# A change to a kernel

A Trainium2 kernel in raw Bass. Each change is traced through the code before it is run; then its result is given, and at the end why.

## The inputs

From the reference program:

~~~python
kernel_name = 'mk_sandwich_d4_jaxref_r8_0198a7'
~~~

The reference program's inputs, by name, type and shape:

~~~text
L0_attn_x: float32 [8, 256, 128]
L0_attn_w_q: float32 [128, 1024]
L0_attn_w_k: float32 [128, 1024]
L0_attn_w_v: float32 [128, 2048]
L0_attn_w_a: float32 [128, 16]
L0_attn_w_b: float32 [128, 16]
L0_attn_w_g: float32 [128, 2048]
L0_attn_w_out: float32 [2048, 128]
L0_attn_A_log: float32 [16]
L0_attn_dt_bias: float32 [16]
L0_attn_conv_q: float32 [1024, 4]
L0_attn_conv_k: float32 [1024, 4]
L0_attn_conv_v: float32 [2048, 4]
L0_attn_norm_w: float32 [128]
L0_ffn_wqkv: float32 [2, 128, 1536]
L0_ffn_q_scale: float32 [2, 64]
L0_ffn_k_scale: float32 [2, 64]
L0_ffn_wo: float32 [2, 512, 128]
L0_ffn_ln_g: float32 [2, 128]
L0_ffn_ln_b: float32 [2, 128]
L0_ffn_w1: float32 [2, 128, 682]
L0_ffn_b1: float32 [2, 682]
L0_ffn_w2: float32 [2, 341, 128]
L0_ffn_b2: float32 [2, 128]
L1_attn_W1_q: float32 [64, 256]
L1_attn_W2_q: float32 [64, 256]
L1_attn_W1_k: float32 [64, 128]
L1_attn_W2_k: float32 [64, 128]
L1_attn_Wv: float32 [128, 128]
L1_attn_bv: float32 [128]
L1_attn_Wo: float32 [128, 128]
L1_attn_bo: float32 [128]
L1_ffn_w1_w: float32 [512, 128]
L1_ffn_w1_s: float32 [512]
L1_ffn_w2_w: float32 [512, 128]
L1_ffn_w2_s: float32 [512]
L1_ffn_h1_w: float32 [512, 512]
L1_ffn_h1_s: float32 [512]
L1_ffn_h2_w: float32 [512, 512]
L1_ffn_h2_s: float32 [512]
L1_ffn_w3_w: float32 [128, 512]
L1_ffn_w3_s: float32 [128]
L2_attn_Wq: float32 [128, 1024]
L2_attn_Wk: float32 [128, 1024]
L2_attn_Wv: float32 [128, 1024]
L2_attn_Wo: float32 [1024, 128]
L2_ffn_gate_W: float32 [128, 8]
L2_ffn_gate_b: float32 [8]
L2_ffn_expert_W: float32 [8, 128, 128]
L2_ffn_expert_b: float32 [8, 128]
L3_attn_ln1_w: float32 [128]
L3_attn_ln1_b: float32 [128]
L3_attn_ln2_w: float32 [128]
L3_attn_ln2_b: float32 [128]
L3_attn_m1_W_in: float32 [512, 128]
L3_attn_m1_conv_w: float32 [256, 4]
L3_attn_m1_conv_b: float32 [256]
L3_attn_m1_W_xp: float32 [136, 256]
L3_attn_m1_W_dt: float32 [256, 8]
L3_attn_m1_dt_b: float32 [256]
L3_attn_m1_A_log: float32 [256, 64]
L3_attn_m1_D: float32 [256]
L3_attn_m1_W_out: float32 [128, 256]
L3_attn_m2_W_in: float32 [512, 128]
L3_attn_m2_conv_w: float32 [256, 4]
L3_attn_m2_conv_b: float32 [256]
L3_attn_m2_W_xp: float32 [136, 256]
L3_attn_m2_W_dt: float32 [256, 8]
L3_attn_m2_dt_b: float32 [256]
L3_attn_m2_A_log: float32 [256, 64]
L3_attn_m2_D: float32 [256]
L3_attn_m2_W_out: float32 [128, 256]
L3_ffn_w_gate: int32 [384, 128]
L3_ffn_w_up: int32 [384, 128]
L3_ffn_w_down: int32 [128, 384]
~~~

## The kernel

This version passes the check below. Parts that the changes do not touch are left out, as marked.

~~~python
from contextlib import ExitStack
import concourse.bass as bass
from concourse import mybir
F32 = mybir.dt.float32
BF16 = mybir.dt.bfloat16
I32 = mybir.dt.int32
ALU = mybir.AluOpType
ACT = mybir.ActivationFunctionType
AXX = mybir.AxisListType.X
P = 128
B, T, D = 8, 256, 128
NT = B * T // P
TPB = T // P
# ... lines 14 to 17 left out
        self.nc, self.dram, self.parts, self.cleared = nc, dram, 0, []
        sb = lambda name, shape, dt=F32: ctx.enter_context(nc.sbuf_tensor(name, shape, dt))
        self.banks = ctx.enter_context(nc.psum_tensor("banks", [P, 8, 512], F32))
        self.bank = [self.banks[:, i, :] for i in range(8)]
        self.X = sb("residual", [P, NT, D])
        self.Y = sb("block_out", [P, NT, D])
        self.HT = sb("norm_featmajor", [P, B, PAD + T])
        self.H = sb("norm", [P, NT, D])
        self.ident = sb("ident", [P, P])
class Part:
# ... lines 28 to 33 left out
    def sb(self, name, shape, dt=F32):
        return self.ctx.enter_context(self.nc.sbuf_tensor(f"{name}_{self.id}", shape, dt))
    def sem(self, name):
        self.sems.append(self.nc.alloc_semaphore(f"{name}_{self.id}"))
        return self.sems[-1]
# ... lines 39 to 50 left out
def load_residual(k):
    nc = k.nc
    with Part(k) as p:
        loaded = p.sem("loaded")
        with nc.Block() as block:
            @block.sync
            def _(sp):
                sp.dma_start(k.X[:], k.dram["x"]).then_inc(loaded, 16)
                sp.dma_start(k.ident[:], k.dram["ident"]).then_inc(loaded, 16)
# ... lines 60 to 63 left out
def store_residual(k):
    nc = k.nc
    with Part(k) as p:
        stored = p.sem("stored")
# ... lines 68 to 72 left out
def layer_norm_steps(nc, dve, src, stats, mv, rstd, var_ready, rstd_ready, r, apply):
    HALF = NT // 2
# ... lines 75 to 88 left out
def normalise(k, add_y=False, make_ht=True, src=None, affine=None, norm=True, meanwhile=None):
# ... lines 90 to 92 left out
    with Part(k) as p:
# ... lines 94 to 97 left out
        H = k.H
        var_ready, rstd_ready = p.sem("var"), p.sem("rstd")
        tile_ready, h_ready, turned = p.sem("tile"), p.sem("h"), p.sem("turned")
# ... lines 101 to 156 left out
def ffn_ternary(k, add_y):
# ... lines 158 to 160 left out
    with Part(k) as p:
# ... lines 162 to 168 left out
        loaded, w3_loaded = p.sem("loaded"), p.sem("w3_loaded")
        pair, gated, prod = p.sem("pair"), p.sem("gated"), p.sem("prod")
        lin = [p.sem("lin1"), p.sem("lin2")]
        gelu = [p.sem("gelu1"), p.sem("gelu2")]
        down, out = p.sem("down"), p.sem("out")
        def weights(sp):
# ... lines 175 to 178 left out
            sp.dma_start(s3[:], k.dram["l1f_s3"].partition_broadcast(P)).then_inc(w3_loaded, 16)
        normalise(k, add_y, meanwhile=weights)
        with nc.Block() as block:
# ... lines 182 to 207 left out
            def _(act):
                act.wait_ge(loaded, 48)
                with act.Fori(0, NCH) as c:
                    for ob in range(KB):
                        act.wait_ge(pair, c * KB + ob + 1)
                        nc.scalar.activation(gate[:, ob, :], k.bank[ob][:], ACT.Silu,
                                             scale=sc[:, 0, ob:ob + 1]).then_inc(gated, 1)
                    for l in range(2):
                        for ob in range(KB):
                            act.wait_ge(lin[l], c * KB + ob + 1)
                            nc.scalar.activation(hid[l + 1][:, ob, :], k.bank[4 * l + ob][:], ACT.Gelu,
                                                 scale=sc[:, 2 + l, ob:ob + 1]).then_inc(gelu[l], 1)
            @block.vector
            def _(dve):
                dve.sem_inc(out, 1)
# ... lines 223 to 234 left out
def ffn_int8(k, add_y):
# ... lines 236 to 239 left out
    with Part(k) as p:
# ... lines 241 to 244 left out
        loaded, scaled = p.sem("loaded"), p.sem("scaled")
        pair, gated, prod, down, out = p.sem("pair"), p.sem("gated"), p.sem("prod"), p.sem("down"), p.sem("out")
# ... lines 247 to 250 left out
        with nc.Block() as block:
# ... lines 252 to 277 left out
            def _(dve):
                dve.sem_inc(out, 1)
# ... lines 280 to 289 left out
def lay_out_experts(i, d, np):
    E = 8
# ... lines 292 to 297 left out
def ffn_experts(k, add_y):
# ... lines 299 to 301 left out
    with Part(k) as p:
# ... lines 303 to 305 left out
        S, M, W, V = (p.sb(n, [P, NT, E]) for n in ("score", "mask", "weight", "tmp"))
# ... lines 307 to 309 left out
        AT = p.sb("weighted_act", [P, 2, E, D])
# ... lines 311 to 315 left out
        loaded, gates, clipped, exped = p.sem("loaded"), p.sem("gates"), p.sem("clipped"), p.sem("exped")
        weighed, w_turned, wt_ready = p.sem("weighed"), p.sem("w_turned"), p.sem("wt_ready")
        experts, staged, biases, biased = p.sem("experts"), p.sem("staged"), p.sem("biases"), p.sem("biased")
        taken_dve, taken_act, summed, added = p.sem("taken_dve"), p.sem("taken_act"), p.sem("summed"), p.sem("added")
# ... lines 320 to 324 left out
        def weights(sp):
            sp.dma_start(gw[:], k.dram["l2f_gw"]).then_inc(loaded, 16)
            sp.dma_start(gb[:], k.dram["l2f_gb"].partition_broadcast(P)).then_inc(loaded, 16)
            sp.dma_start(ew[:], k.dram["l2f_ew"]).then_inc(loaded, 16)
            sp.dma_start(iota[:], k.dram["iota8"].partition_broadcast(P)).then_inc(loaded, 16)
            sp.dma_start(eb[:], k.dram["l2f_eb"]).then_inc(loaded, 16)
        normalise(k, add_y, meanwhile=weights)
        with nc.Block() as block:
            @block.tensor
            def _(pe):
# ... lines 335 to 353 left out
                nc.tensor.transpose(turned, W[:].rearrange("p t e -> p (t e)"), k.ident[:]).then_inc(w_turned, 1)
# ... lines 355 to 363 left out
            def _(act):
                def weigh(t):
# ... lines 366 to 370 left out
                    for e in range(E):
                        src = ZS[:, t, e] if t < STAGED else by_expert(pair(t))[:, e]
                        i = nc.scalar.activation(AT[:, n % 2, e], src, ACT.Identity, scale=W[:, t, e:e + 1])
                    i.then_inc(taken_act, 1)
                def bias(n):
                    act.wait_ge(biases, n + 1)
                    nc.scalar.activation(BS[:, FOUR * n:FOUR * (n + 1), :], bias_bank(n).rearrange("p (t d) -> p t d", d=D),
                                         ACT.Copy).then_inc(biased, 1)
                act.wait_ge(experts, 1)
                nc.scalar.activation(ZS[:, 0], by_expert(pair(0)), ACT.Copy).then_inc(staged, 1)
                act.wait_ge(clipped, 1)
                nc.scalar.activation(W[:], S[:], ACT.Exp).then_inc(exped, 1)
                for t in range(1, STAGED):
                    act.wait_ge(experts, t + 1)
                    nc.scalar.activation(ZS[:, t], by_expert(pair(t)), ACT.Copy).then_inc(staged, 1)
                act.wait_ge(w_turned, 1)
                nc.scalar.activation(WT[:], turned, ACT.Copy).then_inc(wt_ready, 1)
# ... lines 388 to 397 left out
            def _(pool):
                v = nc.gpsimd
                def add_bias(t):
                    pool.wait_ge(biased, t // FOUR + 1)
                    pool.wait_ge(summed, t // 2 + 1)
                    v.tensor_tensor(k.Y[:, t], k.Y[:, t], BS[:, t], ALU.add)
                def add_up(t):
# ... lines 405 to 413 left out
                    v.tensor_tensor(k.Y[:, t], ES[:], BS[:, t], ALU.add)
# ... lines 415 to 418 left out
            def _(dve):
# ... lines 420 to 428 left out
                v.tensor_tensor(S[:], S[:], over(r[:], E), ALU.subtract).then_inc(clipped, 1)
# ... lines 430 to 473 left out
                def add_up(t):
                    n = t // 2
                    v.tensor_reduce(k.Y[:, t], DT[:, n % 3].rearrange("p e d -> p d e"), AXX, ALU.add).then_inc(summed, 1)
# ... lines 477 to 483 left out
def lay_out_flash(i, d, np):
    for n in "qkv":
        d[f"l2a_w{n}"] = i[f"L2_attn_W{n}"]
    d["l2a_wo"] = by_blocks(i["L2_attn_Wo"])
    d["l2a_forget"] = np.tile(np.array([-3e38, 0, 0, 0], np.float32), 4)
    d["l2a_keep"] = np.tile(np.array([0, 1, 1, 1], np.float32), 4)
def flash_attn(k, add_y):
    nc, H, DK, NJ = k.nc, 16, 64, 4
    C = H * DK
    CB = C // P
    HG = 4
    units = [(g, t) for g in range(H // HG) for t in range(TPB)]
    NU = len(units)
# ... lines 497 to 539 stand in the diff
                    if n > 0 or not isinstance(b, int) or b > 0:
                        pe.wait_ge(projected, b * 12 + n)
                    o = k.bank[7]
                    if n < 8:
                        for h in range(2):
                            c = n % 4 * 2 + h
                            i = nc.tensor.matmul(o[:, h * T:(h + 1) * T], w["qk"[n // 4]][:, c * P:(c + 1) * P], xb[:],
                                                 start=True, stop=True)
                    else:
                        t, h = (n - 8) // 2, (n - 8) % 2
                        i = nc.tensor.matmul(o, xb[:, t * P:(t + 1) * P], w["v"][:, h * 512:(h + 1) * 512],
                                             start=True, stop=True)
                    i.then_inc(proj, 1)
                def score(b, slot, u):
                    g, t = units[u]
                    s = u % 2
                    if u == 0:
                        pe.wait_ge(projected, b * 12 + 8)
                    pe.wait_ge(shifted, b * NU + u + 1)
                    for h in range(HG):
                        c, r = (g * HG + h) // 2, (g * HG + h) % 2 * DK
                        i = nc.tensor.matmul(k.bank[2 * s + h % 2][:, h // 2 * T:(h // 2 + 1) * T],
                                             qk2[r:r + DK, slot, 0, c, t * P:(t + 1) * P], qk2[r:r + DK, slot, 1, c, :],
                                             start=True, stop=True)
                    i.then_inc(scores, 1)
                def turn(b, u):
                    s = u % 2
                    pe.wait_ge(weighted, b * NU + u + 3)
                    pe.wait_ge(pt_ready, b * NU + u + 1)
                    for h in range(HG):
                        for kt in range(TPB):
                            n = h * TPB + kt
                            i = nc.tensor.transpose(k.bank[4 + n // 4][:, n % 4 * P:(n % 4 + 1) * P],
                                                    SW[:, s, h, kt * P:(kt + 1) * P], k.ident[:])
                    i.then_inc(turned, 1)
                def values(b, slot, u):
                    g, t = units[u]
                    s = u % 2
# ... lines 578 to 593 stand in the diff
                            project(behind, 1 - slot, FILLS[u][0])
                        if u + 2 < NU:
                            score(b, slot, u + 2)
                        elif more:
                            score(behind, 1 - slot, u + 2 - NU)
# ... lines 599 to 629 stand in the diff
                act.sem_inc(heads_out, 1)
                def read_out(b, slot, n):
                    act.wait_ge(proj, b * 12 + n + 1)
                    nc.scalar.activation(dest(slot, n), k.bank[7], ACT.Copy).then_inc(projected, 1)
                def evacuate(b, u):
                    s = u % 2
                    act.wait_ge(turned, b * NU + u + 3)
                    for h in range(2):
                        i = nc.scalar.activation(PT[:, s, 4 * h:4 * h + 4, :],
                                                 k.bank[4 + h][:].rearrange("p (a q) -> p a q", q=P), ACT.Copy)
                    i.then_inc(pt_ready, 1)
# ... lines 641 to 674 stand in the diff
                with pool.Fori(0, B) as b:
                    for u in range(NU):
                        s = u % 2
                        pool.wait_ge(w_ready, b * NU + u + 1)
                        pool.wait_ge(turned, b * NU + u + 1)
                        nc.gpsimd.tensor_tensor(SW[:, s].rearrange("p h (j t) -> p (h j) t", j=NJ),
                                                S[:, s].rearrange("p h (j t) -> p (h j) t", j=NJ),
                                                over(f[:, s, :], T // NJ), ALU.mult).then_inc(weighted, 1)
            @block.vector
            def _(dve):
# ... lines 685 to 692 stand in the diff
                    for h in range(2):
                        vv.tensor_reduce(bm[:, s, 8 * h:8 * h + 8], k.bank[2 * s + h][:].rearrange("p (a t) -> p a t", a=8),
                                         AXX, ALU.max)
# ... lines 696 to 706 stand in the diff
                                             k.bank[2 * s + h][:].rearrange("p (a t) -> p a t", a=8),
                                             over(m[:, s, 8 * h:8 * h + 8], T // NJ), ALU.subtract)
                    i.then_inc(shifted, 1)
                def weigh(b, u):
# ... lines 711 to 732 stand in the diff
                    for u in range(NU):
                        if u + 1 < NU:
                            shift(b, u + 1)
# ... lines 736 to 741 stand in the diff
def lay_out_plucker(i, d, np):
    wq = [i["L1_attn_W1_q"].T, i["L1_attn_W2_q"].T]
    d["l1a_wx"] = np.concatenate([wq[0][:D], wq[1][:D], i["L1_attn_W1_k"].T, i["L1_attn_W2_k"].T,
                                  i["L1_attn_Wv"].T], 1)
    d["l1a_wprev"] = np.concatenate([wq[0][D:], wq[1][D:]], 1)
    d["l1a_wo"] = i["L1_attn_Wo"].T
    d["l1a_bias"] = np.stack([i["L1_attn_bv"], i["L1_attn_bo"]])
    d["causal"] = np.triu(np.ones((P, P), np.float32))
def plucker_attn(k, add_y):
    nc, H, LC = k.nc, 16, 6
# ... lines 752 to 755 left out
    with Part(k) as p:
        wx, wprev, wo = p.sb("wx", [P, 4 * 64 + D]), p.sb("wprev", [P, 2 * 64]), p.sb("wo", [P, D])
# ... lines 758 to 761 left out
        HALF, STEP = H // 2, P + DH
        v = p.sb("v_spread", [P, TPB * H * P + P // 2])
        v_of = lambda kt, h: v[:, (kt * H + h) * P:(kt * H + h + 1) * P]
        diagonal = lambda kt, a: v[:, (kt * H + a * HALF) * P:(kt * H + a * HALF) * P + HALF * STEP].rearrange(
# ... lines 766 to 770 left out
        E = p.sb("probs", [P, 2, 4, T + P])
        rsum = p.sb("rsum", [P // 2, 2, T])
        OT = p.sb("heads_out_featmajor", [P, T])
        loaded, xb_ready, proj = p.sem("loaded"), p.sem("xb_ready"), p.sem("proj")
        sq_ready, norm_ready, lines_ready = p.sem("sq_ready"), p.sem("norm_ready"), p.sem("lines_ready")
        turned, t_act, t_dve = p.sem("turned"), p.sem("t_act"), p.sem("t_dve")
        scores, exped, masked, heads = p.sem("scores"), p.sem("exped"), p.sem("masked"), p.sem("heads")
        ot_ready, final, done = (p.sem(n) for n in ("ot_ready", "final", "done"))
        zeroed, v_ready = p.sem("zeroed"), p.sem("v_ready")
        out_bank = lambda a: k.bank[6 + a][:, 0:T]
        def weights(sp):
            sp.dma_start(wx[:], k.dram["l1a_wx"]).then_inc(loaded, 16)
            sp.dma_start(wprev[:], k.dram["l1a_wprev"]).then_inc(loaded, 16)
            sp.dma_start(wo[:], k.dram["l1a_wo"]).then_inc(loaded, 16)
            sp.dma_start(bias[:], k.dram["l1a_bias"].partition_broadcast(P)).then_inc(loaded, 16)
            sp.dma_start(causal[:], k.dram["causal"]).then_inc(loaded, 16)
        normalise(k, add_y, meanwhile=weights)
        with nc.Block() as block:
            @block.tensor
            def _(pe):
                pe.wait_ge(loaded, 80)
                def out_of(pe, b, g):
                    s, a = g % 2, g // 2
                    pe.wait_ge(masked, b * G + g + 1)
                    if g == 0 and not (isinstance(b, int) and b == 0):
                        pe.wait_ge(ot_ready, 2 * b)
                    if g == 2 and not (isinstance(b, int) and b == 0):
                        pe.wait_ge(done, b)
# ... lines 799 to 811 left out
                def turn_lines(b):
                    pe.wait_ge(lines_ready, b + 1)
                    for n in range(4):
                        for g in range(G):
                            i = nc.tensor.transpose(k.bank[n][:, g * P:(g + 1) * P],
                                                    qk[:, n // 2, n % 2, 4 * g:4 * g + 4, :].rearrange("p h c -> p (h c)"),
                                                    k.ident[:])
                        i.then_inc(turned, 1)
                def score(b, g):
# ... lines 821 to 825 left out
                    for kt in range(TPB):
                        for r in range(4):
                            rows = slice(SLOT * r, SLOT * (r + 1))
                            i = nc.tensor.matmul(k.bank[r][:, kt * T:kt * T + (T - kt * P)],
                                                 qkT[rows, 1, g, kt * P:(kt + 1) * P], qkT[rows, 0, g, kt * P:T],
                                                 start=True, stop=True)
                    i.then_inc(scores, 1)
                def last_projection(b):
                    pe.wait_ge(ot_ready, 2 * b + 2)
                    for t in range(TPB):
                        i = nc.tensor.matmul(k.bank[7][:, 256 + t * D:256 + (t + 1) * D], OT[:, t * P:(t + 1) * P], wo[:],
                                             start=True, stop=True)
                    i.then_inc(final, 1)
                def batch(b, behind, before):
                    turn_lines(b)
                    if behind is not None:
                        pe.wait_ge(v_ready, b + 1)
                        project(pe, behind)
                    if before is not None:
                        last_projection(before)
                    score(b, 0)
                    for g in range(1, G):
                        score(b, g)
                        out_of(pe, b, g - 1)
                    out_of(pe, b, G - 1)
                project(pe, 0)
                batch(0, 1, None)
                with pe.Fori(1, B - 1) as b:
                    batch(b, b + 1, b - 1)
                batch(B - 1, None, B - 2)
                last_projection(B - 1)
            @block.scalar
            def _(act):
                with act.Fori(0, B) as b:
                    for n in (0, 2):
                        act.wait_ge(turned, b * 4 + n + 1)
                        nc.scalar.activation(qkT[:, n // 2, :, 0:P], k.bank[n].rearrange("p (g t) -> p g t", g=G),
                                             ACT.Copy).then_inc(t_act, 1)
                    for g in range(G):
# ... lines 865 to 868 left out
                        nc.scalar.activation(E[:, s], k.banks[:, 0:4, 0:T + P], ACT.Exp, scale=LC ** -0.5).then_inc(exped, 1)
# ... lines 870 to 885 left out
            def _(dve):
# ... lines 887 to 889 left out
                def load_x(b):
                    vv.tensor_copy(xb[:], k.HT[:, bass.ds(b, 1), PAD - 1:PAD + T].rearrange("p a t -> p (a t)")).then_inc(xb_ready, 1)
# ... lines 892 to 932 left out
                def mask(b, g):
                    dve.wait_ge(exped, b * G + g + 1)
                    for c in (0, T):
                        at = E[:, g % 2, :, c:c + P]
                        i = vv.tensor_tensor(at, at, across(causal[:], 4), ALU.mult)
                    i.then_inc(masked, 1)
                def divide(b, a):
# ... lines 940 to 942 left out
                    vv.tensor_tensor(OT[a * P // 2:(a + 1) * P // 2, :], out_bank(a)[0:P // 2, :], rsum[:, a],
                                     ALU.mult).then_inc(ot_ready, 1)
                def add_bias(b):
                    dve.wait_ge(final, b + 1)
                    vv.tensor_tensor(k.Y[:, bass.ds(b * TPB, TPB), :], k.bank[7][:, 256:512].rearrange("p (t d) -> p t d", d=D),
                                     across(bias[:, 1, :], TPB), ALU.add).then_inc(done, 1)
                def batch(b, behind, before):
                    if behind is not None:
                        load_x(behind)
                    spread(b)
                    for n in (1, 3):
                        dve.wait_ge(turned, b * 4 + n + 1)
                        vv.tensor_copy(qkT[:, n // 2, :, P:T], k.bank[n].rearrange("p (g t) -> p g t", g=G)).then_inc(t_dve, 1)
                    if before is not None:
                        divide(before, 1)
                    if behind is not None:
                        points(behind)
                    mask(b, 0)
                    if behind is not None:
                        norms(behind)
                    if before is not None:
                        add_bias(before)
                    mask(b, 1)
                    mask(b, 2)
                    mask(b, 3)
                    divide(b, 0)
                    if behind is not None:
                        lines(behind)
# ... lines 971 to 1018 left out
def shift_tokens(k, shifted, affine, l):
    nc, HALF = k.nc, D // 2
    with Part(k) as p:
        mats = p.sb("shift", [P, 2, P])
        loaded, moved = p.sem("loaded"), p.sem("moved")
        with nc.Block() as block:
            @block.sync
            def _(sp):
                sp.dma_start(mats[:], k.dram["l0f_shift"]).then_inc(loaded, 16)
                sp.dma_start(affine[:], k.dram[f"l0f_ln{l}"].partition_broadcast(P)).then_inc(loaded, 16)
# ... lines 1029 to 1044 left out
def window_attention_layer(k, l, add_y):
    nc, H, DK, HALF = k.nc, 8, 64, 32
    CB, HG, NU, W0, W1 = H * DK // P, 4, 2, P, 192
    with Part(k) as p:
        wqkv, wo = p.sb("wqkv", [P, 3 * 512]), p.sb("wo", [P, CB, D])
# ... lines 1050 to 1058 left out
        S = p.sb("scores", [P, 2, HG, W0 + W1])
        E = p.sb("probs", [P, 2, HG, W0 + T])
# ... lines 1061 to 1063 left out
        O = p.sb("heads_out", [P, TPB, 512])
        OT = p.sb("heads_out_featmajor", [P, CB, T])
# ... lines 1066 to 1069 left out
        q = {n: p.sem(n) for n in names}
        hout = k.bank[7].rearrange("p (t h d) -> p t h d", t=TPB, h=HG)
        def weights(sp):
            sp.dma_start(wqkv[:], k.dram[f"l0f_wqkv{l}"]).then_inc(q["loaded"], 16)
            sp.dma_start(wo[:], k.dram[f"l0f_wo{l}"]).then_inc(q["loaded"], 16)
            sp.dma_start(qks[:], k.dram[f"l0f_qks{l}"].partition_broadcast(P)).then_inc(q["loaded"], 16)
# ... lines 1076 to 1085 left out
        with nc.Block() as block:
            @block.tensor
            def _(pe):
                pe.wait_ge(q["loaded"], 80)
                def score(b, u):
                    for h in range(HG):
                        hd = HG * u + h
# ... lines 1093 to 1103 left out
                def heads_of(b, u):
                    pe.wait_ge(q["pt_act"], (b * NU + u) * 2 + 2)
                    pe.wait_ge(q["pt_dve"], b * NU + u + 1)
                    pe.wait_ge(q["heads_out"], b * NU + u + 1)
# ... lines 1108 to 1122 left out
                def batch(b, behind):
                    pe.wait_ge(q["rotated"], b + 1)
                    pe.wait_ge(q["y_added"], b + 1)
                    for n in range(4):
                        for c in range(CB):
                            i = nc.tensor.transpose(k.bank[n][:, c * P:(c + 1) * P],
                                                    qk[:, n % 2, n // 2].rearrange("p h d -> p (h d)")[:, c * P:(c + 1) * P],
                                                    k.ident[:])
                        i.then_inc(q["turned"], 1)
                    if behind is not None:
                        project(behind, 0)
                    pe.wait_ge(q["t_act"], b * 2 + 2)
                    pe.wait_ge(q["t_dve"], b * 2 + 2)
                    score(b, 0)
                    if behind is not None:
                        project(behind, 1)
                        pe.wait_ge(q["read_out"], behind * TPB + 2)
                    pe.wait_ge(q["s_read"], b * NU + 1)
                    score(b, 1)
                    turn(b, 0)
                    pe.wait_ge(q["s_read"], b * NU + NU)
                    turn(b, 1)
                    pe.wait_ge(q["v_moved"], b + 1)
                    heads_of(b, 0)
                    heads_of(b, 1)
                    pe.wait_ge(q["heads_out"], b * NU + NU + 1)
                    for n in range(CB * TPB):
                        c, t = n // TPB, n % TPB
                        i = nc.tensor.transpose(k.bank[n // 4][:, n % 4 * P:(n % 4 + 1) * P], O[:, t, c * P:(c + 1) * P],
                                                k.ident[:])
                    i.then_inc(q["o_turned"], 1)
                    pe.wait_ge(q["ot_ready"], b + 1)
                    for t in range(TPB):
                        for c in range(CB):
                            i = nc.tensor.matmul(k.bank[2][:, t * D:(t + 1) * D], OT[:, c, t * P:(t + 1) * P], wo[:, c, :],
                                                 start=c == 0, stop=c == CB - 1)
                    i.then_inc(q["final"], 1)
# ... lines 1160 to 1165 left out
            def _(act):
                def read_out(b, t):
                    act.wait_ge(q["proj"], b * TPB + t + 1)
                    nc.scalar.activation(raw[:, t], k.banks[:, 4:7, :], ACT.Copy).then_inc(q["read_out"], 1)
                def batch(b, behind):
                    if not isinstance(b, int) or b > 0:
                        act.wait_ge(q["heads"], b * NU)
                    act.wait_ge(q["read_out"], b * TPB + TPB)
                    nc.scalar.activation(v[:], raw[:, :, 2, :], ACT.Copy).then_inc(q["v_moved"], 1)
                    for n in (0, 2):
                        act.wait_ge(q["turned"], b * 4 + n + 1)
                        nc.scalar.activation(qkT[:, n // 2, :, 0:P], k.bank[n].rearrange("p (c t) -> p c t", c=CB),
                                             ACT.Copy).then_inc(q["t_act"], 1)
                    if behind is not None:
                        act.wait_ge(q["v_moved"], b + 1)
                        act.wait_ge(q["rotated"], b + 1)
                        for t in range(TPB):
                            read_out(behind, t)
                    for u in range(NU):
                        act.wait_ge(q["maxed"], b * NU + u + 1)
                        for h in range(HG):
                            for t in range(TPB):
                                src = S[:, u, h, 0:W0] if t == 0 else S[:, u, h, W0:]
                                dst = E[:, u, h, 0:W0] if t == 0 else E[:, u, h, W0 + T - W1:]
                                i = nc.scalar.activation(dst, src, ACT.Exp, scale=8.0, bias=mx[:, u, h, t:t + 1],
                                                         accum_out=rs[:, u, h, t:t + 1])
                        i.then_inc(q["exped"], 1)
                    for u in range(NU):
                        for n in (0, 1):
                            act.wait_ge(q["p_turned"], (b * NU + u) * 3 + n + 1)
                            nc.scalar.activation(ET[:, u, 4 * n:4 * n + 4, :], k.bank[TB[u] + n].rearrange("p (a t) -> p a t", t=P),
                                                 ACT.Copy).then_inc(q["pt_act"], 1)
                    act.wait_ge(q["o_turned"], b + 1)
                    for n in range(2):
                        i = nc.scalar.activation(OT[:, 2 * n:2 * n + 2, :], k.bank[n].rearrange("p (c t) -> p c t", t=T), ACT.Copy)
                    i.then_inc(q["ot_ready"], 1)
# ... lines 1202 to 1229 left out
            def _(dve):
                vv = nc.vector
                dve.sem_inc(q["heads_out"], 1)
                dve.sem_inc(q["y_added"], 1)
# ... lines 1234 to 1280 left out
                def out(b, u):
                    dve.wait_ge(q["heads"], b * NU + u + 1)
                    vv.reciprocal(rs[:, u], rs[:, u])
                    dve.drain()
                    for t in range(TPB):
                        i = vv.tensor_tensor(O[:, t, u * 256:(u + 1) * 256].rearrange("p (h d) -> p h d", d=DK),
                                             hout[:, t], over(rs[:, u, :, t], DK), ALU.mult)
                    i.then_inc(q["heads_out"], 1)
                def batch(b, behind):
                    if behind is not None:
                        load_x(behind)
                    for n in (1, 3):
                        dve.wait_ge(q["turned"], b * 4 + n + 1)
                        vv.tensor_copy(qkT[:, n // 2, :, P:T], k.bank[n].rearrange("p (c t) -> p c t", c=CB)).then_inc(q["t_dve"], 1)
                    for u in range(NU):
                        banded(b, u)
                        if behind is not None:
                            norms(behind, u)
                    for u in range(NU):
                        copy_turned(b, u)
                    out(b, 0)
                    if behind is not None:
                        normalised(behind)
                    out(b, 1)
                    if behind is not None:
                        rotated(behind)
                    dve.wait_ge(q["final"], b + 1)
                    y = k.Y[:, bass.ds(b * TPB, TPB), :]
                    vv.tensor_tensor(y, k.bank[2][:, 0:TPB * D].rearrange("p (t d) -> p t d", d=D), y, ALU.add).then_inc(q["y_added"], 1)
                    dve.drain()
# ... lines 1311 to 1318 left out
def window_ffn_layer(k, l):
    nc, KB, CH = k.nc, 3, 512
    NCH, bpc = B * T // CH, CH // T
    with Part(k) as p:
# ... lines 1323 to 1326 left out
        loaded, pair, gated, prod, down, out = (p.sem(n) for n in ("loaded", "pair", "gated", "prod", "down", "out"))
# ... lines 1328 to 1391 left out
def gated_delta(k, add_y):
    normalise(k, add_y)
    nc, H, DK, DV, HG = k.nc, 16, 64, 128, 4
    NG = H // HG
# ... lines 1396 to 1398 left out
    LAG, DEPTH, RING, BK, BLOCKS = 2, 4, 4, 16, 8
    with Part(k) as p:
        wq, wk, wv = p.sb("wq", [P, KD]), p.sb("wk", [P, KD]), p.sb("wv", [P, VD])
        wg, wout = p.sb("wg", [P, VD]), p.sb("wout", [P, H, D])
        tri, hide, ident = p.sb("tri", [P, 2, P]), p.sb("hide", [P, P], BF16), p.sb("ident_bf16", [P, P], BF16)
# ... lines 1404 to 1409 left out
        AT, PT = p.sb("A_turned", [P, RING, TPB, HG, P]), p.sb("QK_turned", [P, RING, TPB, HG, P])
# ... lines 1411 to 1415 left out
        snb, sp, rq2 = (p.sb(n, [P, RING, TPB, HG]) for n in ("minus_beta_k", "beta_k", "q_power"))
# ... lines 1417 to 1420 left out
        wd, S = p.sb("weighted", [P, HG, DV]), p.sb("state", [P, 2, DV])
# ... lines 1422 to 1434 left out
        def quads(eng, step, start):
            at = lambda b, hg: (b * NG + hg, b, hg)
# ... lines 1437 to 1450 left out
        with nc.Block() as block:
# ... lines 1452 to 1474 left out
            def _(pe):
                mm, tr = nc.tensor.matmul, nc.tensor.transpose
                hd = lambda bank, h: k.bank[bank][:, h * P:(h + 1) * P]
# ... lines 1478 to 1630 left out
                def out(a, e, c):
                    qe, b, hg = e
                    wait(pe, "yT", 2 * qe + c + 1)
                    if c == 0:
                        wait(pe, "gate", 2 * qe + 2)
                        if a is not None:
                            wait(pe, "vtok", 2 * a[0] + 2)
                    else:
                        wait(pe, "done", 2 * qe + 1)
                        if a is not None:
                            wait(pe, "conv", 4 * a[0] + 2)
                    for h in range(HG):
                        i = mm(k.bank[5][:, 0:D], yT[:, c, h, :], wout[:, hg * HG + h, :], start=h == 0, stop=h == HG - 1)
                    i.then_inc(q["fin"], 1)
# ... lines 1645 to 1706 left out
            def _(act):
# ... lines 1708 to 1746 left out
                def copy_v(a, c):
# ... lines 1748 to 1751 left out
                    for h in range(HG):
                        i = fn(v[:, hg, c, h, :], k.bank[4 + c][:, h * P:(h + 1) * P], ACT.Identity,
                               scale=rn[:, hg, c, HG + h:HG + h + 1])
# ... lines 1755 to 1996 left out
                    vv.tensor_scalar(sp[:, hg], snb[:, hg], -1.0, None, ALU.mult).then_inc(q["sp"], 1)
# ... lines 1998 to 2089 left out
def delta_prologue(k, p, m):
    nc, H, TH = k.nc, 16, NT * 16
    wab, al = p.sb("wab", [P, 2 * H]), p.sb("alog_dtbias", [P, 2, H])
# ... lines 2093 to 2163 left out
                v.tensor_copy(m["ident"][:], k.ident[:])
# ... lines 2165 to 2167 left out
def lay_out_mamba(i, d, np):
    E, N, R = 2 * D, 64, D // 16
# ... lines 2170 to 2189 left out
        loaded = own.sem("loaded")
# ... lines 2191 to 2230 left out
SN, SE = 64, 2
# ... lines 2232 to 2394 left out
def mamba_scan(k, m, mem):
# ... lines 2396 to 2398 left out
    with Part(k) as p:
# ... lines 2400 to 2409 left out
        CBANK, BBANK, ABANK, LEAD, AHEAD = 2, 3, 4, 4, 2
# ... lines 2411 to 2425 left out
        with nc.Block() as block:
# ... lines 2427 to 2533 left out
            def _(dve):
                v = nc.vector
                v.memset(k.banks[:, ABANK:ABANK + 2 * SE, :], 0.0).then_inc(q["da_zeroed"], 1)
                def scan(c, n, s):
# ... lines 2538 to 2543 left out
                    at = ABANK + s % 2 * SE
# ... lines 2545 to 2602 left out
def build_program(nc, dram, todo=None):
# ... lines 2604 to 2638 left out
    dram = {n: nc.dram_tensor(f"in_{n}", a.shape, mybir.dt.from_np(a.dtype), kind="ExternalInput").ap()
            for n, a in arrays.items()}
# ... lines 2641 to 2644 left out
~~~

## The check

Each version is built for the chip and then run in the instruction-level simulator with its race detector on. The run must end, and the outputs must be finite and agree with the reference within bounds. A version can fail by a data race, a semaphore race, a deadlock, NaN or inf, wrong values, a read of memory that it has not written, or a refusal by the build. The simulator fills memory that was never written with NaN and refuses most reads of bytes that still belong to an earlier tile. The race detector takes semaphore waits and drains, with what follows from them, as order. Queue order serves between TensorE's matmuls and transposes, except in the row-tile case below; on another engine it does not order a compute instruction's write after an earlier compute instruction's read, whatever the distance. It also counts as data races, when nothing orders them, two engines on one PSUM bank and 32-partition quadrant, reads included; two matmuls from different row tiles of one tiling mode into one bank and quadrant; and two Pool instructions in which different Q7 cores both read or both write the same 16 partitions, the cores being counted from each operand's start partition. A wait on an engine's compute instruction covers its earlier compute instructions. Most reads of SBUF or PSUM bytes last written under another tensor's name are refused, padding included.

## Change 1, to the kernel above

~~~diff
--- before.py
+++ after.py
@@ -497,43 +497,45 @@
     with Part(k) as p:
         w = {n: p.sb("w" + n, [P, C]) for n in "qkv"}
         wo = p.sb("wo", [P, CB, D])
-        forget, keep = p.sb("forget", [P, 16]), p.sb("keep", [P, 16])
+        forget = p.sb("forget", [P, 16])
         xb = p.sb("x_batch", [P, T])
         qk2 = p.sb("qk_featmajor", [P, 2, 2, CB, T])
         v2 = p.sb("v", [P, 2, TPB, C])
         S = p.sb("probs", [P, 2, HG, T])
         SW = p.sb("weighted", [P, 2, HG, T])
         PT = p.sb("weighted_keymajor", [P, 2, HG * TPB, P])
-        O = p.sb("heads_out", [P, TPB, C])
         OT = p.sb("heads_out_featmajor", [P, CB, T])
         bm, m, al, ls, rs, f = (p.sb(n, [P, 2, 16]) for n in ("bm", "m", "alpha", "l", "rowsum", "f"))
+        later = lambda x, s: x[:, s, :].rearrange("p (h j) -> p h j", j=NJ)[:, :, 1:]
+        sooner = lambda x, s: x[:, s, :].rearrange("p (h j) -> p h j", j=NJ)[:, :, 0:NJ - 1]
         loaded, xb_ready = p.sem("loaded"), p.sem("xb_ready")
         proj, projected = p.sem("proj"), p.sem("projected")
         scores, shifted, exped = p.sem("scores"), p.sem("shifted"), p.sem("exped")
         w_ready, weighted, turned, pt_ready = p.sem("w_ready"), p.sem("weighted"), p.sem("turned"), p.sem("pt_ready")
         heads, heads_out = p.sem("heads"), p.sem("heads_out")
-        o_turned, ot_ready, final, done = p.sem("o_turned"), p.sem("ot_ready"), p.sem("final"), p.sem("done")
+        final = p.sem("final")
         qk_flat = [qk2[:, n].rearrange("p a c t -> p (a c t)") for n in range(2)]
         v_flat = [v2[:, n].rearrange("p a c -> p (a c)") for n in range(2)]
         dest = lambda slot, n: (qk_flat if n < 8 else v_flat)[slot][:, n % 8 * 512:(n % 8 + 1) * 512]
         FILLS = ((0, 1), (2, 3), (4, 5), (6, 7), (8,), (9,), (10,), (11,))
         def batches(eng, batch):
-            with eng.Fori(0, B // 2 - 1) as i:
-                batch(2 * i, 0, 2 * i + 1)
-                batch(2 * i + 1, 1, 2 * i + 2)
-            batch(B - 2, 0, B - 1)
-            batch(B - 1, 1, None)
+            batch(0, 0, 1, None)
+            batch(1, 1, 2, 0)
+            with eng.Fori(1, B // 2 - 1) as i:
+                batch(2 * i, 0, 2 * i + 1, 2 * i - 1)
+                batch(2 * i + 1, 1, 2 * i + 2, 2 * i)
+            batch(B - 2, 0, B - 1, B - 3)
+            batch(B - 1, 1, None, B - 2)
         def weights(sp):
             for n in "qkv":
                 sp.dma_start(w[n][:], k.dram[f"l2a_w{n}"]).then_inc(loaded, 16)
             sp.dma_start(forget[:], k.dram["l2a_forget"].partition_broadcast(P)).then_inc(loaded, 16)
-            sp.dma_start(keep[:], k.dram["l2a_keep"].partition_broadcast(P)).then_inc(loaded, 16)
             sp.dma_start(wo[:], k.dram["l2a_wo"]).then_inc(loaded, 16)
         normalise(k, add_y, meanwhile=weights)
         with nc.Block() as block:
             @block.tensor
             def _(pe):
-                pe.wait_ge(loaded, 96)
+                pe.wait_ge(loaded, 80)
                 def project(b, slot, n):
                     if n == 0:
                         pe.wait_ge(xb_ready, b + 1)
@@ -578,16 +580,23 @@
                     pe.wait_ge(pt_ready, b * NU + u + 2)
                     pe.wait_ge(heads_out, b * NU + u + 1)
                     if u == 0:
-                        pe.wait_ge(done, b + 1)
                         pe.wait_ge(projected, b * 12 + 12)
                     for h in range(HG):
                         hd = g * HG + h
                         at = h % 2 * 2 + h // 2
                         for kt in range(TPB):
-                            i = nc.tensor.matmul(k.bank[6][:, h * DK:(h + 1) * DK], PT[:, s, at * TPB + kt, :],
-                                                 v2[:, slot, kt, hd * DK:(hd + 1) * DK], start=kt == 0, stop=kt == TPB - 1)
+                            i = nc.tensor.matmul(k.bank[6][h % 2 * DK:(h % 2 + 1) * DK, h // 2 * P:(h // 2 + 1) * P],
+                                                 v2[:, slot, kt, hd * DK:(hd + 1) * DK], PT[:, s, at * TPB + kt, :],
+                                                 start=kt == 0, stop=kt == TPB - 1)
                     i.then_inc(heads, 1)
-                def batch(b, slot, behind):
+                def last_projection(b):
+                    pe.wait_ge(heads_out, b * NU + NU + 1)
+                    for t in range(TPB):
+                        for c in range(CB):
+                            i = nc.tensor.matmul(k.bank[6][:, 256 + t * D:256 + (t + 1) * D], OT[:, c, t * P:(t + 1) * P],
+                                                 wo[:, c, :], start=c == 0, stop=c == CB - 1)
+                    i.then_inc(final, 1)
+                def batch(b, slot, behind, before):
                     more = behind is not None
                     for u in range(NU):
                         if more:
@@ -599,31 +608,19 @@
                         if more and len(FILLS[u]) > 1:
                             project(behind, 1 - slot, FILLS[u][1])
                         turn(b, u)
+                        if u == 1 and before is not None:
+                            last_projection(before)
                         if u > 0:
                             values(b, slot, u - 1)
-                    values(b, slot, NU - 1)
-                    pe.wait_ge(pt_ready, b * NU + NU + 1)
-                    pe.wait_ge(heads_out, b * NU + NU + 1)
-                    if more:
-                        pe.wait_ge(projected, behind * 12 + 12)
-                    for c in range(CB):
-                        for t in range(TPB):
-                            n = c * TPB + t
-                            i = nc.tensor.transpose(k.bank[4 + n // 4][:, n % 4 * P:(n % 4 + 1) * P],
-                                                    O[:, t, c * P:(c + 1) * P], k.ident[:])
-                            if n % 4 == 3:
-                                i.then_inc(o_turned, 1)
-                    pe.wait_ge(ot_ready, b * 4 + 4)
-                    for t in range(TPB):
-                        for c in range(CB):
-                            i = nc.tensor.matmul(k.bank[6][:, t * D:(t + 1) * D], OT[:, c, t * P:(t + 1) * P],
-                                                 wo[:, c, :], start=c == 0, stop=c == CB - 1)
-                    i.then_inc(final, 1)
+                        elif before is not None:
+                            values(before, 1 - slot, NU - 1)
                 for n in range(12):
                     project(0, 0, n)
                 score(0, 0, 0)
                 score(0, 0, 1)
                 batches(pe, batch)
+                values(B - 1, 1, NU - 1)
+                last_projection(B - 1)
             @block.scalar
             def _(act):
                 act.sem_inc(pt_ready, 1)
@@ -641,34 +638,38 @@
                 def out(b, u):
                     g, t = units[u]
                     act.wait_ge(heads, b * NU + u + 1)
-                    nc.scalar.activation(O[:, t, g * HG * DK:(g + 1) * HG * DK], k.bank[6][:, 0:HG * DK],
-                                         ACT.Copy).then_inc(heads_out, 1)
-                def batch(b, slot, behind):
+                    nc.scalar.activation(OT[:, 2 * g:2 * g + 2, t * P:(t + 1) * P],
+                                         k.bank[6][:, 0:2 * P].rearrange("p (c t) -> p c t", t=P), ACT.Copy).then_inc(heads_out, 1)
+                def out_block(b):
+                    act.wait_ge(final, b + 1)
+                    nc.scalar.activation(k.Y[:, bass.ds(b * TPB, TPB), :],
+                                         k.bank[6][:, 256:].rearrange("p (t d) -> p t d", d=D), ACT.Copy)
+                def batch(b, slot, behind, before):
                     for u in range(NU):
                         s = u % 2
                         act.wait_ge(shifted, b * NU + u + 3)
-                        nc.scalar.activation(al[:, s, :], al[:, s, :], ACT.Exp, scale=DK ** -0.5)
+                        nc.scalar.activation(later(al, s), later(al, s), ACT.Exp, scale=DK ** -0.5)
                         nc.scalar.activation(S[:, s], S[:, s], ACT.Exp, scale=DK ** -0.5).then_inc(exped, 1)
                         if u > 0:
                             evacuate(b, u - 1)
+                        elif before is not None:
+                            evacuate(before, NU - 1)
                         if behind is not None:
                             for n in FILLS[u]:
                                 read_out(behind, 1 - slot, n)
+                        if u == 2 and before is not None:
+                            out_block(before)
                         if u > 1:
                             out(b, u - 2)
-                    evacuate(b, NU - 1)
-                    out(b, NU - 2)
-                    out(b, NU - 1)
-                    for n in range(4):
-                        act.wait_ge(o_turned, b * 4 + n + 1)
-                        nc.scalar.activation(OT[:, 2 * n:2 * n + 2, :], k.bank[4 + n][:].rearrange("p (c t) -> p c t", t=T),
-                                             ACT.Copy).then_inc(ot_ready, 1)
-                    act.wait_ge(final, b + 1)
-                    nc.scalar.activation(k.Y[:, bass.ds(b * TPB, TPB), :],
-                                         k.bank[6][:, 0:TPB * D].rearrange("p (t d) -> p t d", d=D), ACT.Copy).then_inc(done, 1)
+                        elif before is not None:
+                            out(before, NU - 2 + u)
                 for n in range(12):
                     read_out(0, 0, n)
                 batches(act, batch)
+                evacuate(B - 1, NU - 1)
+                out(B - 1, NU - 2)
+                out(B - 1, NU - 1)
+                out_block(B - 1)
             @block.gpsimd
             def _(pool):
                 pool.sem_inc(weighted, 2)
@@ -685,8 +686,7 @@
                 vv = nc.vector
                 dve.sem_inc(shifted, 2)
                 dve.sem_inc(turned, 2)
-                dve.sem_inc(done, 1)
-                dve.wait_ge(loaded, 96)
+                dve.wait_ge(loaded, 80)
                 def shift(b, u):
                     s = u % 2
                     dve.wait_ge(scores, b * NU + u + 1)
@@ -696,11 +696,7 @@
                     dve.drain()
                     vv.tensor_tensor_scan(m[:, s, :], forget[:], bm[:, s, :], 0.0, ALU.add, ALU.max)
                     dve.drain()
-                    vv.tensor_tensor(al[:, s, 1:16], m[:, s, 0:15], m[:, s, 1:16], ALU.subtract)
-                    dve.drain()
-                    vv.memset(al[:, s, 0:1], 0.0)
-                    dve.drain()
-                    vv.tensor_tensor(al[:, s, :], al[:, s, :], keep[:], ALU.mult)
+                    vv.tensor_tensor(later(al, s), sooner(m, s), later(m, s), ALU.subtract)
                     dve.wait_ge(weighted, b * NU + u + 1)
                     for h in range(2):
                         i = vv.tensor_tensor(S[:, s, 2 * h:2 * h + 2, :].rearrange("p h (j t) -> p (h j) t", j=NJ),
@@ -711,22 +707,20 @@
                     s = u % 2
                     dve.wait_ge(exped, b * NU + u + 1)
                     vv.tensor_reduce(rs[:, s, :], S[:, s].rearrange("p h (j t) -> p (h j) t", j=NJ), AXX, ALU.add)
-                    vv.tensor_tensor(al[:, s, :], al[:, s, :], keep[:], ALU.mult)
                     dve.drain()
                     vv.tensor_tensor_scan(ls[:, s, :], al[:, s, :], rs[:, s, :], 0.0, ALU.mult, ALU.add)
                     dve.drain()
                     vv.reciprocal(f[:, s, :], ls[:, s, :])
                     dve.drain()
                     f4 = f[:, s, :].rearrange("p (h j) -> p h j", j=NJ)
-                    a4 = al[:, s, :].rearrange("p (h j) -> p h j", j=NJ)
-                    vv.tensor_tensor(f4[:, :, 0:3], f4[:, :, 0:3], a4[:, :, 1:4], ALU.mult)
+                    vv.tensor_tensor(f4[:, :, 0:3], f4[:, :, 0:3], later(al, s), ALU.mult)
                     for j in (2, 1, 0):
                         dve.drain()
                         i = vv.tensor_tensor(f4[:, :, j], f4[:, :, j], f4[:, :, j + 1], ALU.mult)
                     i.then_inc(w_ready, 1)
                 def load_x(b):
                     vv.tensor_copy(xb[:], k.HT[:, bass.ds(b, 1), PAD:PAD + T].rearrange("p a t -> p (a t)")).then_inc(xb_ready, 1)
-                def batch(b, slot, behind):
+                def batch(b, slot, behind, before):
                     if behind is not None:
                         dve.wait_ge(proj, b * 12 + 12)
                         load_x(behind)
@@ -736,6 +730,8 @@
                         elif behind is not None:
                             shift(behind, 0)
                         weigh(b, u)
+                vv.memset(al[:], 0.0)
+                dve.drain()
                 load_x(0)
                 shift(0, 0)
                 batches(dve, batch)
~~~

### Trace

1. Hunks in order.
- Setup: drops `keep`, `O` and the semaphores `o_turned`, `ot_ready`, `done`; adds the views `later` and `sooner` ([P,4,3]); `batches` now passes a fourth argument `before`; loads fall from 96 to 80.
- PE `values`: the operands swap, and bank 6 is written at partitions `h % 2 * DK`, columns 0:256; the `done` wait goes.
- PE `last_projection`: new, bank 6 columns 256:512; issued at u == 1 of the next batch. `values(before, ..., 7)` moves to u == 0 of the next batch.
- ACT: `out` writes `OT` directly; new `out_block` reads bank 6 columns 256: into `k.Y` at u == 2; the tail work is deferred; the alpha exp covers `later(al, s)` only.
- DVE: the `keep` multiplications go, and one `memset` of `al` is added before the loops.

2. Loads. q, k, v, forget and wo are five DMAs of 16, so 80. Both `wait_ge(loaded, 80)` need the full count.

3. Trips. With B = 8: batches 0 and 1, `Fori(1, 3)` giving 2 to 5, then 6 and 7. `before` is None, 0, 1..4, 5, 6. The slot of `before` is `1 - slot`, as `values(before, 1 - slot, NU - 1)` says.

4. Does the new matmul have legal, correct operands? The stationary operand is v2 [128, 64], the moving one PT [128, 128], the output [64, 128] at partition 0 or 64. Head 4g+h, dimension d is feature 256g+64h+d, so block 2g+h//2 and partition (h%2)*64+d. That is where `OT[:, 2 * g:2 * g + 2, ...]` puts it, in the layout that `wo[:, c, :]` had before. K is 128 throughout, so no two row tiles appear.

5. Do accumulation groups clear each other? The Trainium skill's PSUM page says that a first matmul clears written-bits over the bank and its quadrants, not data. Each kt pair (start, then stop) runs to its end before the next group, and each 8-step chain of `last_projection` likewise, so no open group loses its bits.

6. `al`. Column j = 0 was forced to 0 by `keep`; now `vv.memset(al[:], 0.0)` with a drain precedes `shift(0, 0)`, and every later write goes through `later`. The scan therefore still multiplies by 0 at each head start, and never-written bytes are not read. The rewrite of `later(al, s)` in `shift(b, u)` follows drains after the reads of unit u-2. ACT's exp waits on `shifted`, whose instruction follows the alpha subtraction on DVE, and `weigh` waits on `exped`.

7. Deadlock over deferred work? Middle batch b = 2, before = 1. PE u=0: `turn(2, 0)` waits `pt_ready` 17, given by `evacuate(1, 7)` at ACT u=0. Then `values(1, ..., 7)` waits `pt_ready` 17 and `heads_out` 16, which `out(1, 6)` gives at ACT u=0; `out(1, 6)` needs `heads` 15, from PE's previous batch. PE u=1: `turn(2, 1)` needs `pt_ready` 18, from `evacuate(2, 0)` at ACT u=1. `last_projection(1)` waits `heads_out` 17, from `out(1, 7)` at ACT u=1, whose `heads` 16 came at PE u=0. ACT u=1 reads out projections 2 and 3, issued earlier at PE u=1. No cycle.

8. PT and OT reuse. `evacuate(b, 1)` waits for `turn(b, 1)`, which follows `values(before, 7)` on PE. `out(b, 0)` overwrites `OT` after `heads` of `values(b, 0)`, which PE issues after `last_projection(before)`. The wait covers those earlier matmuls, so neither buffer is rewritten while still being read.

9. Bank 6: what separates `out_block(before)`, which reads columns 256:, from `values(b, ..., 0)`, which PE issues directly after `last_projection(before)`? The columns differ, but the Trainium skill's PSUM page has two engines collide on one bank and quadrant even at disjoint columns. `values` covers partitions 0 to 127, as does the read. The removed line `pe.wait_ge(done, b + 1)` used to hold PE back.

10. Middle batch b = 2. `values(2, ..., 0)` waits `pt_ready` 18, `heads_out` 17 and `projected` 36; none depends on `out_block(1)`. From ACT's side: at u=2, before `out_block(1)`, it runs `read_out(3, ..., 4)` and `read_out(3, ..., 5)`. Those wait on `proj` of `project(behind, ..., 4)`, issued at PE u=2, after `values(2, ..., 0)`. So the matmul has finished before the read. The next write, `values(2, ..., 1)`, waits `heads_out` 18, from `out(2, 0)`, which ACT issues after `out_block(1)`, and the wait covers it. Ordered on both sides, but the first only through `read_out`.

11. Last batch, b = 7: `batch(B - 1, 1, None, B - 2)`. `behind` is None, so `if behind is not None:` skips the `read_out` calls. ACT at u=2 then has:
- `wait_ge(shifted, 61)`: `shift(7, 2)`, which needs `scores` 59, from `score(7, ..., 2)` at PE u=0, and `weighted` 59, from Pool's unit (7, 0). Neither follows `last_projection(6)`.
- `evacuate(7, 1)`: `turned` 60, from `turn(7, 1)`, issued before `last_projection(6)`.
- `out_block(6)`: `final` 7, from `last_projection(6)` itself.

None of these shows `values(7, ..., 0)` finished. ACT's `heads` wait for it sits in `out(7, 0)`, after `out_block(6)`.

12. PE's side at b = 7, u=1: `values(7, 1, 0)` waits `pt_ready` 58 (`evacuate(7, 0)`, ACT u=1), `heads_out` 57 (`out(6, 7)`, ACT u=1) and `projected` 96 (finished in batch 6). All precede `out_block(6)` on ACT. So the PE writes to bank 6, all four quadrants, and the ACT read of bank 6 have no order in either direction.

13. Remaining places. `out_block(7)` follows the last PE work and waits `final` 8. `v2` of slot `1 - slot` is overwritten only from u=4, after `proj` of a matmul behind `values(before, ..., 7)`. Each semaphore keeps one incrementing engine plus its initial `sem_inc`, as before.

14. Weighing. The layout, the alpha handling and the deferred waits hold. The middle batches are saved only by the `read_out` waits; the last batch lacks them. The forecast is a PSUM bank conflict on bank 6 between `out_block(6)` and `values(7, 1, 0)`, missing on every schedule as an ordering, so the race detector should report it.

Verdict before the run: it fails with a data race (chance of passing: 5 in 100).

### Result

The version failed with a data race.

~~~text
PsumBankConflict: PSUM bank conflict (core 0): Activation READ(banks) and the earlier PE WRITE(banks) both use PSUM bank 6, partitions 0-31, and nothing orders them: the earlier instruction is PE instruction #8432 and engine Activation is only synchronized with PE instructions through #8426.
Prior Instruction I-11166 :  PE Matmult out=[dt.float32@banks_set+3200:[[4096, 64], [1, 128]]] in=[dt.float32@weighted_keymajor_19_set+384:[[2048, 128], [1, 128]], dt.float32@v_19_set+3200:[[4096, 128], [1, 64]]] start_tensor_calc=False stop_tensor_calc=True tile_size=(128, 64) tile_position=(0, 0) 
Current Instruction I-11963 : ACT Activation wait:S[final_19]>=7 out=[dt.float32@block_out_set+1536:[[2048, 128], [1, 256]]] in=[dt.float32@banks_set+3328:[[4096, 128], [1, 256]], 0, 1, 0] func=ActivationFunctionType.Copy 
~~~

## Trying a fix

Step 11 found it: the Activation read is `out_block(6)`, waiting on `final_19` at 7, and PE #8432 belongs to `values(7, 1, 0)` on bank 6. A repair can show those matmuls finished before the read; `heads` 57 does, while `heads_out` 58 already holds back the next ones.

~~~diff
--- before.py
+++ after.py
@@ -659,4 +659,5 @@
                                 read_out(behind, 1 - slot, n)
                         if u == 2 and before is not None:
+                            act.wait_ge(heads, b * NU + 1)
                             out_block(before)
                         if u > 1:
~~~

`heads` reaches `b * NU + 1` only when `values(b, slot, 0)` has finished, with or without `read_out`. The following `values` call needs `heads_out` from `out(b, 0)`, issued after `out_block`, so both sides are ordered. No cycle arises: `out(b, 0)` already waits for the same count directly afterwards, and `values(b, slot, 0)` needs nothing from `out_block`. The batches before the last had raised no race report; a second fault could remain in the last batch or the epilogue. Chance of passing: 93 in 100.

The patched version passed the check.

The run bears out both orders: the new wait on `heads` at `b * NU + 1` puts `values(b, slot, 0)` before the read, and the wait on `heads_out` that was already there puts the next `values` call after it. The version was not run on a chip. This is a cure: bank 6 really is read only after `values(b, slot, 0)`. Where `behind` is set, `read_out` already gave that order. In the last batch the overlap of `out_block` with those matmuls is given up. No other printed place shows the same gap.

## Why change 1 failed

The deciding rule, that two engines must not be on one bank and quadrant at once even at disjoint columns, is on the Trainium skill's PSUM page. Before the change `pe.wait_ge(done, b + 1)` held PE back until ACT had read the projection out. On a chip an overlap raises `PSUM_COLLISION` and corrupts the read; not run there.

The trace in hindsight. The forecast was right, and by the real cause. Steps 9, 11 and 12 decided it, and they hold: with `behind` None nothing before `out_block(6)` on ACT waits for `values(7, 1, 0)`. The waits recounted in steps 7 and 10 to 12 agree with the code. The pass of the patched version agrees with the closings of steps 4 to 8, and leaves no other pair on bank 6 open for the race detector.

To carry over. When work is deferred into the next loop trip and a completion wait is dropped, check the last trip separately, since waits guarded by `behind is not None` may have been the only order. Compare PSUM accesses by bank and quadrant, not by columns.
